# A change to a kernel

A Trainium2 kernel in raw Bass. Each change is traced through the code before it is run; then its result is given, and at the end why.

## The kernel

This version passes the check below. Parts that the changes do not touch are left out, as marked.

~~~python
import math
from contextlib import ExitStack
import concourse.bass as bass
from concourse import mybir
ALU = mybir.AluOpType
ACT = mybir.ActivationFunctionType
AXIS_FREE = mybir.AxisListType.X
F32 = mybir.dt.float32
F16 = mybir.dt.float16
BF16 = mybir.dt.bfloat16
I32 = mybir.dt.int32
I8 = mybir.dt.int8
F8 = mybir.dt.float8e4
REDUCE_MAX = bass.bass_isa.ReduceOp.max
P = 128
F = 256
FC = F // P
H = 4
DH = F // H
DV = DH + 1
PAIRS = H // 2
CHUNK = 256
KT = CHUNK // P
QG = 512
QT = QG // P
CLIP = 10.0
SCALE = float(DH) ** -0.5
RAW_CLIP = CLIP / SCALE
EXP_BIAS = CLIP - 6 * math.log(2.0)
SOURCE_BIAS = 12 * math.log(2.0)
EPS = 1e-5
SLOPE = 0.2
ONE_IN_F8 = 56.0
FACTORS = 4
MINUS_DST = 2
RATIO = 3
DMA = 16
def allocators(nc, ctx, phase):
    def sb(name, shape, dt):
        return ctx.enter_context(nc.sbuf_tensor(f"{phase}_{name}", shape, dt))
    def ps(name, shape, dt):
        return ctx.enter_context(nc.psum_tensor(f"{phase}_{name}", shape, dt))
    def sem(name):
        return ctx.enter_context(nc.semaphore(f"{phase}_{name}"))
    return sb, ps, sem
def hold(engine, semaphore, value, held):
    engine.wait_ge(semaphore, value)
    engine.sem_inc(held, 1)
class Scratch:
    def __init__(self, nc, B, N):
        NT = N // P
        self.q = nc.dram_tensor("q_split", [B, PAIRS, 2, P, N], F16, kind="Internal")
        self.k = nc.dram_tensor("k_split", [B, PAIRS, 2, P, N], F16, kind="Internal")
        self.v = nc.dram_tensor("v_split", [B, H, P, NT * 2 * DV], F16, kind="Internal")
        self.v32 = nc.dram_tensor("v_whole", [B, H, P, NT * DV], F32, kind="Internal")
        self.ctx = nc.dram_tensor("context", [B, N, F], F32, kind="Internal")
        self.x1 = nc.dram_tensor("x_layer1", [B, N, F], F32, kind="Internal")
        self.v1 = nc.dram_tensor("v1_ones", [B, H, P, NT * DV], F32, kind="Internal")
        self.e = nc.dram_tensor("edge_terms", [B, P, NT * 2 * H], F32, kind="Internal")
        self.src = nc.dram_tensor("src_rows", [B * H * NT, P], F32, kind="Internal")
        self.factors = nc.dram_tensor("factors", [B, H, P, FACTORS * NT], F32, kind="Internal")
# ... lines 62 to 76 left out
    def for_layer0(self, nc, ctx, N):
        sb, ps, sem = allocators(nc, ctx, "layer0")
        self.clip_mask = sb("clip_mask", [P, N // P, N], I8)
        self.wqT = sb("wqT", [P, FC, F], F32)
        self.wkT = sb("wkT", [P, FC, F], F32)
        self.wvT = sb("wvT", [P, FC, F], F32)
        self.bq = sb("bq", [P, PAIRS], F32)
        self.bk = sb("bk", [P, PAIRS], F32)
        self.bv = sb("bv", [P, F], F32)
    def for_layer1(self, nc, ctx, N):
        sb, ps, sem = allocators(nc, ctx, "layer1")
        self.no_edge = sb("no_edge", [P, N], I8)
# ... lines 89 to 106 left out
        def _(sp):
            for m, name in enumerate(("Wq", "Wk", "Wv", "Wo")):
                sp.dma_start(raw[:, m], w[name].rearrange("(c p) f -> p c f", p=P)).then_inc(raw_loaded, DMA)
            sp.dma_start(c.w1[:, :, 0:F], w["W"].rearrange("(c p) f -> p c f", p=P)).then_inc(w1_loaded, DMA)
            sp.dma_start(a_rows[:].rearrange("p s d -> p (s d)"), w["a"].partition_broadcast(P)).then_inc(w1_loaded, DMA)
            for dst, name in ((c.bv, "bv"), (c.bo, "bo"), (c.gamma, "gamma"), (c.beta, "beta")):
                sp.dma_start(dst[:], w[name].partition_broadcast(P)).then_inc(rows_loaded, DMA)
            with nc.allow_non_contiguous_dma(reason="two small bias columns"):
                for dst, name in ((c.bq, "bq"), (c.bk, "bk")):
                    sp.dma_start(dst[:], w[name].rearrange("(c p) -> p c", p=P)).then_inc(rows_loaded, DMA)
            hold(sp, rows_loaded, 6 * DMA, sp_held)
# ... lines 118 to 131 left out
        def _(pe):
            pe.wait_ge(raw_loaded, 4 * DMA)
            pe.wait_ge(ident_ready, 1)
            for m in range(4):
                for oc in range(FC):
                    for fc in range(FC):
                        mm = nc.tensor.transpose(turned[m][:, fc, oc * P:(oc + 1) * P],
                                                 raw[:, m, oc, fc * P:(fc + 1) * P], c.ident[:])
                mm.then_inc(turned_ready, 1)
        @block.scalar
        def _(act):
            for m, dst in enumerate((c.wqT, c.wkT, c.wvT, c.woT)):
                act.wait_ge(turned_ready, m + 1)
                nc.scalar.copy(dst[:], turned[m][:]).then_inc(copied, 1)
            act.wait_ge(copied, 4)
# ... lines 147 to 163 left out
def project_layer0(nc, c, s, x, adj, B, N):
    NT = N // P
    STEP = 512
    TT = STEP // P
    ITERATIONS = B * N // (2 * STEP)
    ROWS = NT // ITERATIONS
    assert ROWS * ITERATIONS == NT
    HALF = 8
    HALVES = NT // HALF
    x_steps = x.rearrange("b n f -> (b n) f").rearrange("(i t p) f -> i p t f", p=P, t=TT)
    adj_rows = adj.rearrange("(i p) j -> i p j", p=P)
    STEPS = N // STEP
# ... lines 176 to 214 left out
            def load_x(b, st):
                i = st % 2
                hold(sp, x_turned, STEPS * b + st, sp_held)
                at = x_steps[bass.ds(STEPS * b + st, 1)].rearrange("o p t f -> (o p) t f")
                sp.dma_start(x_in[i][:], at).then_inc(x_loaded[i], DMA)
            def load_adj(row):
                sp.dma_start(adj_in[:], adj_rows[bass.ds(row, 1)].rearrange("o p j -> (o p) j")
                             ).then_inc(adj_loaded, DMA)
# ... lines 223 to 274 left out
            def turn_x(n, i):
                n, i = n + i // 2, i % 2
                pe.wait_ge(x_loaded[i], DMA * (n + 1))
                if not (isinstance(n, int) and n == 0 and i == 0):
                    pe.wait_ge(xT_ready, 2 * n + i)
                for fc in range(FC):
                    for t in range(TT):
                        mm = nc.tensor.transpose(xT_ps[:, fc, t * P:(t + 1) * P],
                                                 x_in[i][:, t, fc * P:(fc + 1) * P], c.ident[:])
                mm.then_inc(x_turned, 1)
            def turn_masks(n, r, half):
                count = HALVES * (ROWS * n + r) + half
                pe.wait_ge(adj_coded, 1 + ROWS * n + r + 1)
                pe.wait_ge(mask_ready, 2 + 2 * count)
                for j in range(HALF):
                    col = (half * HALF + j) * P
                    mm = nc.tensor.transpose(code_ps[half % 2][:, j, :], code[:, col:col + P], c.ident16[:])
                mm.then_inc(mask_turned, 1)
# ... lines 293 to 323 left out
            def copy_x(n, i):
                n, i = n + i // 2, i % 2
                act.wait_ge(x_turned, 1 + 2 * n + i + 1)
                nc.scalar.copy(xT[i][:], xT_ps[:]).then_inc(xT_ready, 1)
# ... lines 328 to 349 left out
            def code_row(row):
                dve.wait_ge(adj_loaded, DMA * (row + 1))
                dve.wait_ge(mask_turned, HALVES * (row + 1))
                nc.vector.tensor_scalar(if_zero[:], adj_in[:], 0.0, -2 * RAW_CLIP, ALU.is_equal, ALU.mult
                                        ).then_inc(zeros_ready, 1)
                dve.wait_ge(zeros_ready, row + 1)
                nc.vector.scalar_tensor_tensor(out=code[:], in0=adj_in[:], scalar=0.0, in1=if_zero[:],
                                               op0=ALU.is_gt, op1=ALU.add).then_inc(adj_coded, 1)
            def keep_masks(row, half):
                dve.wait_ge(mask_turned, HALVES * (row + 1) + half + 1)
                tiles = slice(half * HALF, (half + 1) * HALF)
                nc.vector.tensor_scalar(c.clip_mask[:, tiles, bass.ds(row * P, P)], code_ps[half % 2][:],
                                        0.0, RAW_CLIP, ALU.min, ALU.add).then_inc(mask_ready, 1)
                nc.vector.tensor_scalar(c.edge_bytes[:, tiles, bass.ds(row * P, P)], code_ps[half % 2][:],
                                        0.0, ONE_IN_F8, ALU.is_gt, ALU.mult).then_inc(mask_ready, 1)
# ... lines 365 to 388 left out
def attend_layer0(nc, c, s, B, N):
    NQ, NCH = N // QG, N // CHUNK
    HEAD_UNITS = NQ * NCH
    BODY_UNITS = 2 * HEAD_UNITS
    PAIR_COUNT = B * PAIRS
    UNITS = BODY_UNITS * PAIR_COUNT
    GROUPS = 2 * NQ
    NT = N // P
    S_RING, P_RING, O_RING = 2, 8, 4
    AHEAD = 5
    EXP_AHEAD = 4
    MASK_AHEAD = 2
    assert BODY_UNITS % P_RING == 0 and NCH % O_RING == 0 and AHEAD < P_RING and PAIR_COUNT > 2
    with ExitStack() as ctx:
# ... lines 403 to 433 left out
        LEVELS = NCH.bit_length() - 1
        assert NCH == 1 << LEVELS and LEVELS >= 1
        def unit(u):
            return u // HEAD_UNITS, u % HEAD_UNITS // NCH, u % NCH
        SPLIT_BY = [("DVE", "Pool", "DVE", "Pool", "DVE", "PE", "Pool", "DVE",
                     "DVE", "Pool", "DVE", "Pool", "PE", "DVE", "PE", "DVE")[u % 16] for u in range(BODY_UNITS)]
        def rest_count(it, u):
            mine = [x == SPLIT_BY[u] for x in SPLIT_BY]
            ready = {"DVE": rest_dve, "Pool": rest_pool}[SPLIT_BY[u]]
            return ready, sum(mine) * it + sum(mine[:u + 1])
# ... lines 444 to 465 left out
            def store_group(b, h, g):
                hold(sp, context_ready, NQ * (H * b + h) + g + 1, sp_held)
                dst = s.ctx[bass.ds(b, 1), g * QG:(g + 1) * QG, h * DH:(h + 1) * DH]
                sp.dma_start(dst.rearrange("o (t p) d -> p (o t) d", p=P), context[g % 2][:]
                             ).then_inc(context_stored[g % 2], DMA)
            def batch(b, last):
                for h in range(H):
                    for g in range(NQ):
                        if g == 0 and not (last and h == H - 1):
                            load_head(b, h + 1)
                        store_group(b, h, g)
# ... lines 477 to 540 left out
            def exponentials(it, u):
                if u >= BODY_UNITS:
                    it, u = it + 1, u - BODY_UNITS
                act.wait_ge(masked, BODY_UNITS * it + u + 1)
                nc.scalar.activation(probs[u % P_RING][:], probs[u % P_RING][:], ACT.Exp, bias=c.exp_bias[:],
                                     scale=SCALE).then_inc(probs_ready, 1)
            def copy_sums(it, u):
                g = u // NCH
                if u % NCH == 0:
                    act.wait_ge(group_free, GROUPS * it + g + 1)
                act.wait_ge(probs_free, P_RING + BODY_UNITS * it + u + 1)
                nc.scalar.copy(sums[g % 2][:, u % NCH * QT:(u % NCH + 1) * QT, :], o_ps[u % O_RING][:, :, 0:DV]
                               ).then_inc(sums_free, 1)
# ... lines 554 to 565 left out
        def _(dve):
            LATE = 2
            def mask(it, u):
                if u >= BODY_UNITS:
                    it, u = it + 1, u - BODY_UNITS
                hh, g, j = unit(u)
                dve.wait_ge(scores_ready, BODY_UNITS * it + u + 1)
                dve.wait_ge(probs_free, BODY_UNITS * it + u + 1)
                nc.vector.scalar_tensor_tensor(
                    out=probs[u % P_RING][:], in0=s_ps[u % S_RING][:], scalar=-RAW_CLIP,
                    in1=c.clip_mask[:, KT * j:KT * (j + 1), g * QG:(g + 1) * QG],
                    op0=ALU.max, op1=ALU.min).then_inc(masked, 1)
            def take_rest(it, u):
                if SPLIT_BY[u] != "DVE":
                    return
                dve.wait_ge(probs_ready, BODY_UNITS * it + u + 1)
                p = probs[u % P_RING]
                nc.vector.tensor_tensor(rest[u % P_RING][:], p[:], p[:].bitcast(BF16)[:, :, 1::2], ALU.subtract
                                        ).then_inc(rest_dve, 1)
            def invert(it, g):
                dve.wait_ge(sums_free, O_RING + BODY_UNITS * it + NCH * (g + 1))
                nc.vector.reciprocal(inverse[g % 2][:], sums[g % 2][:, :, DH]).then_inc(inverse_ready, 1)
            def iteration(it, last):
                for u in range(BODY_UNITS):
# ... lines 590 to 593 left out
                    if u % NCH == LATE and g >= 0:
                        invert(it, g)
                    elif u % NCH == LATE and not (isinstance(it, int) and it == 0):
                        invert(it - 1, GROUPS - 1)
                if last:
# ... lines 599 to 606 left out
        def _(pool):
            def take_rest(it, u):
                if SPLIT_BY[u] != "Pool":
                    return
                pool.wait_ge(probs_ready, BODY_UNITS * it + u + 1)
                p = probs[u % P_RING]
                nc.gpsimd.tensor_tensor(rest[u % P_RING][:], p[:], p[:].bitcast(BF16)[:, :, 1::2], ALU.subtract
                                        ).then_inc(rest_pool, 1)
# ... lines 615 to 617 left out
                def scale():
                    pool.wait_ge(inverse_ready, count + 1)
                    if not (isinstance(count, int) and count == 0):
                        pool.wait_ge(context_ready, count)
                    nc.gpsimd.tensor_tensor(scaled[:], sums[i][:, :, 0:DH],
                                            inverse[i][:].unsqueeze(2).to_broadcast([P, NCH * QT, DH]), ALU.mult
                                            ).then_inc(group_free, 1)
# ... lines 625 to 639 left out
            def iteration(it, last):
                for u in range(BODY_UNITS):
                    take_rest(it, u)
                    g, place = u // NCH - 1, u % NCH - FIRST_STEP
                    if place < 0 or place > LEVELS or (g < 0 and isinstance(it, int) and it == 0):
                        continue
                    (group_steps(it, g) if g >= 0 else group_steps(it - 1, GROUPS - 1))[place]()
                if last:
                    for step in group_steps(it, GROUPS - 1):
                        step()
            FIRST_STEP = NCH - LEVELS - 1
# ... lines 651 to 655 left out
def finish_layer0(nc, c, s, x, B, N):
    NT = N // P
    TILES = NT // 2
    CHUNKS = TILES // 2
    V1 = F + 2 * H
    with ExitStack() as ctx:
# ... lines 662 to 701 left out
        STORES = 2
# ... lines 703 to 715 left out
            def store_x1(b, i):
                rows = slice(i * TILES * P, (i + 1) * TILES * P)
                hold(sp, out_ready, 2 * b + i + 1, sp_held)
                at = s.x1[bass.ds(b, 1), rows, :].rearrange("o (t p) f -> p (o t) f", p=P)
                sp.dma_start(at, x_out[i][:]).then_inc(x1_stored[i], DMA)
            def store_v1(b, i):
                hold(sp, v1_ready, 2 + TILES * (2 * b + i + 1), sp_held)
                at = s.v1[bass.ds(b, 1), :, :, i * TILES * DV:(i + 1) * TILES * DV]
                sp.dma_start(at.rearrange("o h p w -> p (o h) w"), v1[i][:].rearrange("p h t d -> p h (t d)")
                             ).then_inc(stored[i], DMA)
                at = s.e[bass.ds(b, 1), :, i * TILES * 2 * H:(i + 1) * TILES * 2 * H]
                sp.dma_start(at.rearrange("o p w -> (o p) w"), edge[i][:].rearrange("p t e -> p (t e)")
                             ).then_inc(stored[i], DMA)
# ... lines 729 to 733 left out
            def batch(b):
                load(b + 1, 0)
                store_x1(b, 0)
                if not isinstance(b, int):
                    store_v1(b - 1, 1)
                load(b + 1, 1)
                store_x1(b, 1)
                store_v1(b, 0)
# ... lines 742 to 758 left out
            def add_bo(b, i):
                b, i = b + i // 2, i % 2
                pool.wait_ge(loaded[i], DMA * (b + 1))
                if not (isinstance(b, int) and b == 0):
                    pool.wait_ge(dve_step, 2 * (2 * b + i) - 2)
                nc.gpsimd.tensor_tensor(x_res[i][:], x_in[i][:],
                                        c.bo[:].unsqueeze(1).to_broadcast([P, TILES, F]), ALU.add
                                        ).then_inc(biased, 1)
            def add_beta(b, i):
                b, i = b + i // 2, i % 2
                pool.wait_ge(x1_stored[i], DMA * (b + 1))
                if not (isinstance(b, int) and b == 0 and i == 0):
                    pool.wait_ge(out_turned, CHUNKS * (2 * b + i))
                nc.gpsimd.tensor_tensor(x_out[i][:], x_in[i][:],
                                        c.beta[:].unsqueeze(1).to_broadcast([P, TILES, F]), ALU.add
                                        ).then_inc(shifted, 1)
            def take_rstd(b, i, norm):
                count = 2 * (2 * b + i) + norm + 1
                pool.wait_ge(moments_ready[norm], 2 * b + i + 1)
                nc.gpsimd.tensor_tensor(var_eps[:, norm], moments[:, norm, :, 1], c.eps[:, 0:TILES], ALU.add
                                        ).then_inc(variance_ready, 1)
                pool.wait_ge(variance_ready, count)
                nc.gpsimd.tensor_tensor(rstd[:, norm], var_eps[:, norm], c.minus_half[:, 0:TILES], ALU.pow
                                        ).then_inc(rstd_ready[norm], 1)
            def half(b, i, bo=True, beta=True):
                take_rstd(b, i, 0)
                if beta:
                    add_beta(b, i + 1)
                take_rstd(b, i, 1)
                if bo:
                    add_bo(b, i + 2)
# ... lines 790 to 802 left out
                def turn(k):
                    if k >= 2:
                        pe.wait_ge(turned_copied, CHUNKS * half + k - 1)
                    for fc in range(FC):
                        for t in range(2):
                            mm = nc.tensor.transpose(turn_ps[k % 2][:, fc, t, :],
                                                     context[i][:, 2 * k + t, fc * P:(fc + 1) * P], c.ident[:])
                    mm.then_inc(turned, 1)
                def project(k):
                    pe.wait_ge(turned_copied, CHUNKS * half + k + 1)
                    if not (isinstance(half, int) and half == 0):
                        pe.wait_ge(added, CHUNKS * (half - 1) + k + 1)
                    for t in range(2):
                        for fc in range(FC):
                            mm = nc.tensor.matmul(o_ps[k][:, t, :], contextT[k % 2][:, fc, t, :],
                                                  c.woT[:, fc, :], start=fc == 0, stop=fc == FC - 1)
                    mm.then_inc(projected, 1)
# ... lines 820 to 855 left out
            def front(b, i):
                half = 2 * b + i
                for k in range(CHUNKS):
                    count = CHUNKS * half + k
                    act.wait_ge(turned, count + 1)
                    if not (isinstance(count, int) and count < 2):
                        act.wait_ge(projected, count - 1)
                    nc.scalar.copy(contextT[k % 2][:], turn_ps[k % 2][:]).then_inc(turned_copied, 1)
            def back(b, i):
                half = 2 * b + i
                for k in range(CHUNKS):
                    act.wait_ge(out_turned, CHUNKS * (half + 1) + k + 1)
                    nc.scalar.copy(outT[i][:, k], turn_ps[k % 2][:]).then_inc(out_copied, 1)
                act.wait_ge(stored[i], STORES * DMA * (b + 1))
                for t in range(TILES):
                    act.wait_ge(v1_projected, TILES * half + t + 1)
                    nc.scalar.copy(edge[i][:, t, :], v1_ps[t % 2][:, F:V1])
                    nc.scalar.copy(v1[i][:, :, t, 0:DH], v1_ps[t % 2][:, 0:F].rearrange("p (h d) -> p h d", h=H)
                                   ).then_inc(v1_ready, 1)
            act.wait_ge(ones_ready, 1)
            act.sem_inc(v1_ready, 2)
            front(0, 0)
            if B > 1:
                with act.Fori(0, B - 1) as b:
                    front(b, 1)
                    back(b, 0)
                    front(b + 1, 0)
                    back(b, 1)
            front(B - 1, 1)
            back(B - 1, 0)
            back(B - 1, 1)
        @block.vector
        def _(dve):
            def take_moments(half, norm, source):
                if norm == 0 and not (isinstance(half, int) and half == 0):
                    dve.wait_ge(moments_ready[1], half)
                for t in range(TILES):
                    last = nc.vector.bn_stats(stats[:, t, :], source[:, t, :])
                last.then_inc(stats_ready, 1)
                hold(dve, stats_ready, 2 * half + 1 + norm, held)
                for t in range(TILES):
                    last = nc.vector.bn_aggr(moments[:, norm, t, :], stats[:, t, :])
                last.then_inc(moments_ready[norm], 1)
            def residual(b, i):
                b, i = b + i // 2, i % 2
                half = 2 * b + i
                X = x_res[i]
                dve.wait_ge(biased, half + 1)
                for k in range(CHUNKS):
                    dve.wait_ge(projected, CHUNKS * half + k + 1)
                    nc.vector.tensor_tensor(X[:, 2 * k:2 * k + 2, :], o_ps[k][:], X[:, 2 * k:2 * k + 2, :],
                                            ALU.add).then_inc(added, 1)
                dve.wait_ge(added, CHUNKS * (half + 1))
                take_moments(half, 0, X)
            def first_norm(b, i):
                half = 2 * b + i
                X, G = x_res[i], x_out[i]
                dve.wait_ge(moments_ready[0], half + 1)
                for t in range(TILES):
                    last = nc.vector.scalar_tensor_tensor(
                        out=X[:, t, :], in0=X[:, t, :], scalar=moments[:, 0, t, 0:1], in1=c.gamma[:],
                        op0=ALU.subtract, op1=ALU.mult)
                last.then_inc(dve_step, 1)
                dve.wait_ge(dve_step, 2 * half + 1)
                dve.wait_ge(rstd_ready[0], half + 1)
                dve.wait_ge(shifted, half + 1)
                for t in range(TILES):
                    last = nc.vector.scalar_tensor_tensor(
                        out=G[:, t, :], in0=X[:, t, :], scalar=rstd[:, 0, t:t + 1], in1=G[:, t, :],
                        op0=ALU.mult, op1=ALU.add)
                last.then_inc(dve_step, 1)
                dve.wait_ge(dve_step, 2 * half + 2)
                take_moments(half, 1, G)
            def second_norm(b, i):
                half = 2 * b + i
                G = x_out[i]
                dve.wait_ge(moments_ready[1], half + 1)
                dve.wait_ge(rstd_ready[1], half + 1)
                for t in range(TILES):
                    last = nc.vector.tensor_scalar(G[:, t, :], G[:, t, :], moments[:, 1, t, 0:1],
                                                   rstd[:, 1, t:t + 1], ALU.subtract, ALU.mult)
                last.then_inc(out_ready, 1)
            residual(0, 0)
            with dve.Fori(0, B - 1) as b:
                for i in range(2):
                    first_norm(b, i)
                    second_norm(b, i)
                    residual(b, i + 1)
            first_norm(B - 1, 0)
            second_norm(B - 1, 0)
            residual(B - 1, 1)
            first_norm(B - 1, 1)
            second_norm(B - 1, 1)
def prepare_layer1(nc, c, s, B, N):
    NT = N // P
    COLS = B * H * NT
    BLOCKS = COLS // P
    MM = 512
    with ExitStack() as ctx:
        sb, ps, sem = allocators(nc, ctx, "prepare1")
        edge = sb("edge_all", [P, B, NT, 2 * H], F32)
        highest = sb("highest", [P, B, H], F32)
        top = sb("top", [P, B, H], F32)
        src = sb("src", [P, B, H, NT], F32)
        d = sb("d", [P, B, H, NT], F32)
        total = sb("s_plus", [P, B, H, NT], F32)
        above = sb("s_above", [P, B, H, NT], F32)
        factors = sb("factors", [P, B, H, FACTORS, NT], F32)
        rows = sb("src_rows_sb", [P, BLOCKS, P], F32)
        ones = sb("ones16", [P, P], BF16)
        rows_ps = ps("rows_ps", [P, BLOCKS, P], F32)
        degree = ps("degree", [P, N], F32)
        loaded = sem("edge_loaded")
        highest_ready = sem("highest_ready")
        top_ready = sem("top_ready")
        src_ready = sem("src_ready")
        dve_step = sem("dve_step")
        exponents_ready = sem("exponents_ready")
        exp_ready = sem("exp_ready")
        negated = sem("negated")
        ones_ready = sem("ones_ready")
        degree_ready = sem("degree_ready")
        rows_ready = sem("rows_ready")
        rows_copied = sem("rows_copied")
        no_edge_ready = sem("no_edge_ready")
        stored = sem("stored")
        sp_held = sem("sp_held")
        block = ctx.enter_context(nc.Block())
        @block.sync
        def _(sp):
            sp.dma_start(edge[:].rearrange("p b t e -> p b (t e)"), s.e[:, :, :].rearrange("b p w -> p b w")
                         ).then_inc(loaded, DMA)
            hold(sp, rows_copied, 1, sp_held)
            width = min(P, COLS)
            sp.dma_start(s.src[:, :].rearrange("(k p) w -> p k w", p=width), rows[0:width]).then_inc(stored, DMA)
            hold(sp, negated, 1, sp_held)
            hold(sp, exp_ready, 3, sp_held)
            for b in range(B):
                sp.dma_start(s.factors[b].rearrange("h p w -> p h w"),
                             factors[:, b].rearrange("p h k t -> p h (k t)")).then_inc(stored, DMA)
            hold(sp, stored, (B + 1) * DMA, sp_held)
        @block.gpsimd
        def _(pool):
            nc.gpsimd.memset(ones[:], 1.0).then_inc(ones_ready, 1)
            pool.wait_ge(highest_ready, 1)
            nc.gpsimd.partition_all_reduce(top[:].rearrange("p b h -> p (b h)"),
                                           highest[:].rearrange("p b h -> p (b h)"), P, REDUCE_MAX
                                           ).then_inc(top_ready, 1)
        @block.tensor
        def _(pe):
            pe.wait_ge(ones_ready, 1)
            for j in range(NT):
                for q in range(N // MM):
                    mm = nc.tensor.matmul(degree[:, q * MM:(q + 1) * MM], ones[:],
                                          c.edge_bytes[:, j, q * MM:(q + 1) * MM].bitcast(F8), start=j == 0, stop=j == NT - 1)
            mm.then_inc(degree_ready, 1)
            pe.wait_ge(src_ready, 1)
            for k in range(BLOCKS):
                mm = nc.tensor.transpose(rows_ps[:, k, :],
                                         src[:].rearrange("p b h t -> p (b h t)")[:, k * P:(k + 1) * P], c.ident[:])
            mm.then_inc(rows_ready, 1)
        @block.scalar
        def _(act):
            act.wait_ge(rows_ready, 1)
            nc.scalar.copy(rows[:], rows_ps[:]).then_inc(rows_copied, 1)
            act.wait_ge(exponents_ready, 1)
            for k, source, scale, bias in ((0, d[:], 1.0, c.source_bias[:]), (1, d[:], SLOPE, c.source_bias[:]),
                                           (RATIO, above[:], SLOPE - 1.0, 0.0)):
                nc.scalar.activation(factors[:, :, :, k, :].rearrange("p b h t -> p (b h) t"),
                                     source.rearrange("p b h t -> p (b h) t"), ACT.Exp, bias=bias, scale=scale
                                     ).then_inc(exp_ready, 1)
        @block.vector
        def _(dve):
            dve.wait_ge(loaded, DMA)
            dst = edge[:, :, :, H:2 * H].rearrange("p b t h -> p b h t")
            for b in range(B):
                last = nc.vector.tensor_reduce(highest[:, b], dst[:, b], AXIS_FREE, ALU.max)
            last.then_inc(highest_ready, 1)
            for b in range(B):
                last = nc.vector.tensor_copy(src[:, b], edge[:, b, :, 0:H].rearrange("p t h -> p h t"))
            last.then_inc(src_ready, 1)
            for b in range(B):
                last = nc.vector.tensor_scalar(factors[:, b, :, MINUS_DST, :], dst[:, b], -1.0, None, ALU.mult)
            last.then_inc(negated, 1)
            dve.wait_ge(top_ready, 1)
            dve.wait_ge(src_ready, 1)
            for b in range(B):
                at = top[:, b].unsqueeze(2).to_broadcast([P, H, NT])
                nc.vector.tensor_tensor(d[:, b], dst[:, b], at, ALU.subtract)
                last = nc.vector.tensor_tensor(total[:, b], src[:, b], at, ALU.add)
            last.then_inc(dve_step, 1)
            dve.wait_ge(dve_step, 1)
            nc.vector.tensor_scalar(above[:], total[:], 0.0, None, ALU.max).then_inc(exponents_ready, 1)
            dve.wait_ge(degree_ready, 1)
            nc.vector.tensor_scalar(c.no_edge[:], degree[:], 0.0, ONE_IN_F8, ALU.is_equal, ALU.mult).then_inc(no_edge_ready, 1)
            dve.wait_ge(no_edge_ready, 1)
def attend_layer1(nc, c, s, out, B, N):
    NT = N // P
    TH = NT // 2
    PAIR = 2
    UNITS = NT // PAIR
    BODY_UNITS = H * UNITS
    S_RING, G_RING = 4, 4
    EVICT_AT = G_RING - 2
    BANK_T = 3
    BANKS = -(-NT // BANK_T)
    PSUM_BANKS = 8
    WORDS = N // 4
    LEVELS = NT.bit_length() - 1
    PREP_STEPS = 5 + LEVELS
    assert BODY_UNITS % S_RING == 0 and BODY_UNITS % G_RING == 0 and H * BANKS % PSUM_BANKS == 0 and B > 2
    with ExitStack() as ctx:
        sb, ps, sem = allocators(nc, ctx, "attend1")
        src_row = [sb(f"src_row{i}", [P, N], F32) for i in range(2)]
        factors = [sb(f"factors{i}", [P, FACTORS, NT], F32) for i in range(H)]
        values = [sb(f"values{i}", [P, NT, DV], F32) for i in range(2)]
        product = sb("product", [P, 2, NT, DV], F32)
        high = [sb(f"high{i}", [P, 2, NT, DV], BF16) for i in range(2)]
        low = [sb(f"low{i}", [P, 2, NT, DV], F16) for i in range(2)]
        total = sb("total", [P, TH, DV], F32)
        total_high = [sb(f"total_high{i}", [P, DV], BF16) for i in range(2)]
        total_low = [sb(f"total_low{i}", [P, DV], F16) for i in range(2)]
        sign = [sb(f"sign{i}", [P, PAIR, N], I8) for i in range(S_RING)]
        positive = [sb(f"positive{i}", [P, PAIR, N], I8) for i in range(G_RING)]
        negative = [sb(f"negative{i}", [P, PAIR, N], I8) for i in range(G_RING)]
        sums = [sb(f"sums{i}", [P, NT, DV], F32) for i in range(2)]
        inverse = sb("inverse", [P, NT], F32)
        hidden = sb("hidden", [P, NT, F], F32)
        x1 = [sb(f"x1_{k}", [P, TH, F], F32) for k in range(2)]
        work = [sb(f"work{k}", [P, TH, F], F32) for k in range(2)]
        stats = [sb(f"stats{k}", [P, TH, 6], F32) for k in range(2)]
        moments = [sb(f"moments{k}", [P, TH, 2], F32) for k in range(2)]
        var_eps = [sb(f"var_eps{k}", [P, TH], F32) for k in range(2)]
        rstd = [sb(f"rstd{k}", [P, TH], F32) for k in range(2)]
        shift = [sb(f"shift{k}", [P, TH], F32) for k in range(2)]
        acc = [ps(f"acc{k}", [P, BANK_T, 2, DV], F32) for k in range(PSUM_BANKS)]
        src_loaded = [sem(f"src_loaded{i}") for i in range(2)]
        head_loaded = [sem(f"head_loaded{i}") for i in range(2)]
        x1_loaded = [sem(f"x1_loaded{k}") for k in range(2)]
        prep_step = sem("prep_step")
        split_ready = sem("split_ready")
        sign_ready = sem("sign_ready")
        positive_ready = sem("positive_ready")
        negative_ready = sem("negative_ready")
        matrices_free = sem("matrices_free")
        bank_summed = sem("bank_summed")
        banks_evicted = sem("banks_evicted")
        negatives_scaled = sem("negatives_scaled")
        inverse_ready = sem("inverse_ready")
        group_ready = sem("group_ready")
        exp_ready = sem("exp_ready")
        x1_added = sem("x1_added")
        mid_ready = sem("mid_ready")
        stats_ready = sem("stats_ready")
        moments_ready = sem("moments_ready")
        variance_ready = sem("variance_ready")
        held = sem("held")
        rstd_ready = sem("rstd_ready")
        shift_ready = sem("shift_ready")
        normed = sem("normed")
        stored = [sem(f"out_stored{k}") for k in range(2)]
        sp_held = sem("sp_held")
        pe_held = sem("pe_held")
        block = ctx.enter_context(nc.Block())
        def bank_tiles(k):
            return slice(k * BANK_T, min((k + 1) * BANK_T, NT))
        def loads_of(b, h):
            return H // 2 * b + h // 2 + 1
        @block.sync
        def _(sp):
            def load_head(b, h):
                head = H * b + h
                bb, hh = (b, h) if h < H else (b + 1, h - H)
                i = hh % 2
                counted = isinstance(head, int)
                if not (counted and head < 2):
                    hold(sp, split_ready, head - 1, sp_held)
                at = s.v1[bass.ds(bb, 1), hh].rearrange("o p w -> (o p) w")
                sp.dma_start(values[i][:].rearrange("p t d -> p (t d)"), at).then_inc(head_loaded[i], DMA)
                if not (counted and head < H):
                    hold(sp, banks_evicted, PSUM_BANKS + BANKS * (head - H + 1), sp_held)
                at = s.factors[bass.ds(bb, 1), hh].rearrange("o p w -> (o p) w")
                sp.dma_start(factors[hh][:].rearrange("p k t -> p (k t)"), at).then_inc(head_loaded[i], DMA)
                if not (counted and head < 2):
                    hold(sp, sign_ready, NT * (head - 1), sp_held)
                at = s.src[bass.ds(head * NT, NT), :].rearrange("t p -> (t p)").partition_broadcast(P)
                sp.dma_start(src_row[i][:], at).then_inc(src_loaded[i], DMA)
            def half_of(t, b, k):
                return t[bass.ds(b, 1), k * TH * P:(k + 1) * TH * P, :].rearrange("o (t p) f -> p (o t) f", p=P)
            def load_x1(b, k):
                if not (isinstance(b, int) and b == 0):
                    hold(sp, normed, 2 * b + k + 1, sp_held)
                sp.dma_start(x1[k][:], half_of(s.x1, b, k)).then_inc(x1_loaded[k], DMA)
            def store_out(b, k):
                hold(sp, normed, 2 + 2 * b + k + 1, sp_held)
                sp.dma_start(half_of(out, b, k), work[k][:]).then_inc(stored[k], DMA)
            def batch(b, first=False, last=False):
                for h in range(H):
                    if not (last and h == H - 1):
                        load_head(b, h + 1)
                    if h == H - 1 and not first:
                        for k in range(2):
                            store_out(b - 1, k)
                            load_x1(b, k)
            for k in range(2):
                sp.sem_inc(stored[k], DMA)
            load_head(0, 0)
            for k in range(2):
                load_x1(0, k)
            batch(0, first=True)
            with sp.Fori(1, B - 1) as b:
                batch(b)
            batch(B - 1, last=True)
            for k in range(2):
                store_out(B - 1, k)
            for k in range(2):
                hold(sp, stored[k], DMA * (B + 1), sp_held)
        @block.gpsimd
        def _(pool):
            def take_rstd(b, k):
                pool.wait_ge(moments_ready, 2 + 2 * b + k + 1)
                nc.gpsimd.tensor_tensor(var_eps[k][:], moments[k][:, :, 1], c.eps[:, 0:TH], ALU.add
                                        ).then_inc(variance_ready, 1)
                pool.wait_ge(variance_ready, 2 * b + k + 1)
                nc.gpsimd.tensor_tensor(rstd[k][:], var_eps[k][:], c.minus_half[:, 0:TH], ALU.pow
                                        ).then_inc(rstd_ready, 1)
            with pool.Fori(0, B) as b:
                for k in range(2):
                    take_rstd(b, k)
        @block.tensor
        def _(pe):
            def unit(b, u):
                h, q = u // UNITS, u % UNITS
                i = h % 2
                if q == 0:
                    hold(pe, split_ready, H * b + h + 1, pe_held)
                hold(pe, negative_ready, BODY_UNITS * b + u + 1, pe_held)
                matrices = (positive[u % G_RING][:].bitcast(F8), negative[u % G_RING][:].bitcast(F8))
                for t in range(NT):
                    bank = BANKS * h + t // BANK_T
                    to = acc[bank % PSUM_BANKS][:, t % BANK_T].rearrange("p s d -> p (s d)")
                    cols = slice(t * P, (t + 1) * P)
                    first = q == 0 and t % BANK_T == 0
                    if first:
                        hold(pe, banks_evicted, H * BANKS * b + bank + 1, pe_held)
                    for j2 in range(PAIR):
                        j = PAIR * q + j2
                        for side in range(2):
                            for part in (high[i], low[i]):
                                mm = nc.tensor.matmul(to[:, side * DV:(side + 1) * DV], matrices[side][:, j2, cols],
                                                      part[:, side, j, :], start=first, stop=False,
                                                      skip_group_check=True)
                                first = False
                    if t == NT - 1:
                        mm.then_inc(matrices_free, 1)
                    if q == UNITS - 1:
                        ends = t == NT - 1 or t % BANK_T == BANK_T - 1
                        for part, totals in enumerate((total_high, total_low)):
                            mm = nc.tensor.matmul(to[:, 0:DV], c.no_edge[:, cols].bitcast(F8), totals[i][:],
                                                  start=False, stop=part == 1 and ends, skip_group_check=True)
                        if ends:
                            mm.then_inc(bank_summed, 1)
            pe.sem_inc(matrices_free, G_RING)
            with pe.Fori(0, B) as b:
                for u in range(BODY_UNITS):
                    unit(b, u)
        EXP_AFTER = (UNITS, UNITS + 2)
        @block.scalar
        def _(act):
            def take_sign(b, u, j2):
                h, q = u // UNITS, u % UNITS
                if q == 0 and j2 == 0:
                    act.wait_ge(src_loaded[h % 2], DMA * loads_of(b, h))
                    act.wait_ge(head_loaded[h % 2], 2 * DMA * loads_of(b, h))
                if j2 == 0 and not (isinstance(b, int) and b == 0 and u < S_RING):
                    act.wait_ge(positive_ready, BODY_UNITS * b + u - S_RING + 1)
                j = PAIR * q + j2
                nc.scalar.activation(sign[u % S_RING][:, j2, :], src_row[h % 2][:], ACT.Sign,
                                     bias=factors[h][:, MINUS_DST, j:j + 1], scale=-1.0).then_inc(sign_ready, 1)
            def exponential(b, k):
                act.wait_ge(group_ready, H * (b + 1))
                act.wait_ge(stored[k], DMA * (b + 1))
                nc.scalar.activation(work[k][:], hidden[:, k * TH:(k + 1) * TH], ACT.Exp).then_inc(exp_ready, 1)
            def norm(b, k, t):
                if t == 0:
                    act.wait_ge(shift_ready, 2 + 2 * b + k + 1)
                mm = nc.scalar.activation(work[k][:, t, :], x1[k][:, t, :], ACT.Identity,
                                          bias=shift[k][:, t:t + 1], scale=rstd[k][:, t:t + 1])
                if t == TH - 1:
                    mm.then_inc(normed, 1)
            def batch(b, first=False):
                for u in range(BODY_UNITS):
                    h, q = u // UNITS, u % UNITS
                    for j2 in range(PAIR):
                        take_sign(b, u, j2)
                        if h == H - 1 and not first:
                            t = PAIR * q + j2
                            norm(b - 1, t // TH, t % TH)
                    if u in EXP_AFTER and not first:
                        exponential(b - 1, EXP_AFTER.index(u))
            batch(0, first=True)
            with act.Fori(1, B) as b:
                batch(b)
            for k in range(2):
                exponential(B - 1, k)
            for k in range(2):
                for t in range(TH):
                    norm(B - 1, k, t)
        @block.vector
        def _(dve):
            def words(t):
                return t.rearrange("p a n -> p (a n)").bitcast(I32)
            def edges(u):
                q = u % UNITS
                return words(c.edge_bytes[:, PAIR * q:PAIR * (q + 1), :])
            def take_positive(b, u):
                dve.wait_ge(sign_ready, PAIR * (BODY_UNITS * b + u + 1))
                dve.wait_ge(matrices_free, BODY_UNITS * b + u + 1)
                nc.vector.tensor_tensor(words(positive[u % G_RING][:]), words(sign[u % S_RING][:]), edges(u),
                                        ALU.bitwise_and).then_inc(positive_ready, 1)
            def take_negative(b, u):
                dve.wait_ge(positive_ready, BODY_UNITS * b + u + 1)
                nc.vector.tensor_tensor(words(negative[u % G_RING][:]), words(positive[u % G_RING][:]), edges(u),
                                        ALU.bitwise_xor).then_inc(negative_ready, 1)
            def multiply(b, h, side):
                head = H * b + h
                i = h % 2
                if side == 0:
                    dve.wait_ge(head_loaded[i], 2 * DMA * loads_of(b, h))
                    if not (isinstance(head, int) and head < 2):
                        dve.wait_ge(matrices_free, G_RING + UNITS * (head - 1))
                factor = factors[h][:, side, :].unsqueeze(2).to_broadcast([P, NT, DV])
                if side == 0 and not (isinstance(head, int) and head == 0):
                    dve.wait_ge(prep_step, PREP_STEPS * (head - 1) + 4)
                nc.vector.tensor_tensor(product[:, side], values[i][:], factor, ALU.mult).then_inc(prep_step, 1)
            def take_high(b, h):
                dve.wait_ge(prep_step, PREP_STEPS * (H * b + h) + 2)
                nc.vector.tensor_copy(high[h % 2][:], product[:]).then_inc(prep_step, 1)
            def take_low(b, h):
                dve.wait_ge(prep_step, PREP_STEPS * (H * b + h) + 3)
                nc.vector.tensor_tensor(low[h % 2][:], product[:], high[h % 2][:], ALU.subtract
                                        ).then_inc(prep_step, 1)
            def add_values(b, h, level):
                width = TH >> level
                if level == 0:
                    pairs = values[h % 2][:, 0:width, :], values[h % 2][:, width:2 * width, :]
                else:
                    dve.wait_ge(prep_step, PREP_STEPS * (H * b + h) + 4 + level)
                    pairs = total[:, 0:width, :], total[:, width:2 * width, :]
                nc.vector.tensor_tensor(total[:, 0:width, :], *pairs, ALU.add).then_inc(prep_step, 1)
            def split_total(b, h, part):
                head = H * b + h
                i = h % 2
                dve.wait_ge(prep_step, PREP_STEPS * head + 4 + LEVELS + part)
                if part == 0:
                    nc.vector.tensor_copy(total_high[i][:], total[:, 0, :]).then_inc(prep_step, 1)
                else:
                    nc.vector.tensor_tensor(total_low[i][:], total[:, 0, :], total_high[i][:], ALU.subtract
                                            ).then_inc(split_ready, 1)
            def scale_bank(b, h, k):
                head = H * b + h
                i = h % 2
                if k == 0 and not (isinstance(head, int) and head < 2):
                    dve.wait_ge(group_ready, head - 1)
                dve.wait_ge(bank_summed, BANKS * head + k + 1)
                tiles = bank_tiles(k)
                count = tiles.stop - tiles.start
                factor = factors[h][:, RATIO, tiles].unsqueeze(2).to_broadcast([P, count, DV])
                nc.vector.tensor_tensor(sums[i][:, tiles], acc[(BANKS * h + k) % PSUM_BANKS][:, 0:count, 1], factor,
                                        ALU.mult).then_inc(negatives_scaled, 1)
            def add_bank(b, h, k):
                i = h % 2
                dve.wait_ge(negatives_scaled, BANKS * (H * b + h) + k + 1)
                tiles = bank_tiles(k)
                nc.vector.tensor_tensor(sums[i][:, tiles],
                                        acc[(BANKS * h + k) % PSUM_BANKS][:, 0:tiles.stop - tiles.start, 0],
                                        sums[i][:, tiles], ALU.add).then_inc(banks_evicted, 1)
            def invert(b, h):
                head = H * b + h
                dve.wait_ge(banks_evicted, PSUM_BANKS + BANKS * (head + 1))
                if not (isinstance(head, int) and head == 0):
                    dve.wait_ge(group_ready, head)
                nc.vector.reciprocal(inverse[:], sums[h % 2][:, :, DH]).then_inc(inverse_ready, 1)
            def divide(b, h):
                if h == 0 and not (isinstance(b, int) and b == 0):
                    dve.wait_ge(mid_ready, 2 * b)
                dve.wait_ge(inverse_ready, H * b + h + 1)
                nc.vector.tensor_tensor(hidden[:, :, h * DH:(h + 1) * DH], sums[h % 2][:, :, 0:DH],
                                        inverse[:].unsqueeze(2).to_broadcast([P, NT, DH]), ALU.mult
                                        ).then_inc(group_ready, 1)
            def add_x1(b, k):
                dve.wait_ge(exp_ready, 2 * b + k + 1)
                dve.wait_ge(x1_loaded[k], DMA * (b + 1))
                nc.vector.scalar_tensor_tensor(out=work[k][:], in0=work[k][:], scalar=1.0, in1=x1[k][:], op0=ALU.min,
                                               op1=ALU.add).then_inc(x1_added, 1)
            def add_positive(b, k):
                dve.wait_ge(x1_added, 2 * b + k + 1)
                part = hidden[:, k * TH:(k + 1) * TH]
                nc.vector.scalar_tensor_tensor(out=x1[k][:], in0=part, scalar=0.0, in1=work[k][:], op0=ALU.max,
                                               op1=ALU.add).then_inc(mid_ready, 1)
            def take_stats(b, k, part):
                if part == 0:
                    dve.wait_ge(mid_ready, 2 * b + k + 1)
                    dve.wait_ge(moments_ready, 2 * b + k + 1)
                for t in range(part * TH // 2, (part + 1) * TH // 2):
                    last = nc.vector.bn_stats(stats[k][:, t, :], x1[k][:, t, :])
                if part == 1:
                    last.then_inc(stats_ready, 1)
            def take_moments(b, k):
                hold(dve, stats_ready, 2 * b + k + 1, held)
                hold(dve, shift_ready, 2 * b + k + 1, held)
                for t in range(TH):
                    last = nc.vector.bn_aggr(moments[k][:, t, :], stats[k][:, t, :])
                last.then_inc(moments_ready, 1)
            def take_shift(b, k):
                dve.wait_ge(rstd_ready, 2 * b + k + 1)
                dve.wait_ge(normed, 2 * b + k + 1)
                nc.vector.scalar_tensor_tensor(out=shift[k][:], in0=moments[k][:, :, 0], scalar=-1.0, in1=rstd[k][:],
                                               op0=ALU.mult, op1=ALU.mult).then_inc(shift_ready, 1)
            def finish_head(b, h, q):
                if q == EVICT_AT:
                    for k in range(BANKS):
                        scale_bank(b, h, k)
                        if k > 0:
                            add_bank(b, h, k - 1)
                    add_bank(b, h, BANKS - 1)
                elif q == EVICT_AT + 1:
                    invert(b, h)
                elif q == EVICT_AT + 2:
                    divide(b, h)
            def prepare_head(b, h, q):
                if q in (1, 2):
                    multiply(b, h, q - 1)
                elif q == EVICT_AT + 1:
                    take_high(b, h)
                elif q == EVICT_AT + 2:
                    take_low(b, h)
                elif q == UNITS - 2:
                    add_values(b, h, 0)
                    add_values(b, h, 1)
                elif q == UNITS - 1:
                    for level in range(2, LEVELS):
                        add_values(b, h, level)
                    for part in range(2):
                        split_total(b, h, part)
            def finish_batch(b, h, q):
                at = UNITS * h + q - UNITS
                if at in (1, 2):
                    (add_x1, add_positive)[at - 1](b, 0)
                elif at == 4:
                    add_x1(b, 1)
                    add_positive(b, 1)
                elif 6 <= at < 10:
                    take_stats(b, (at - 6) // 2, at % 2)
                elif at == 10:
                    for k in range(2):
                        take_moments(b, k)
                elif at == 12:
                    for k in range(2):
                        take_shift(b, k)
            def extras(b, u, first, last):
                h, q = u // UNITS, u % UNITS
                if not first:
                    finish_batch(b - 1, h, q)
                if h > 0:
                    finish_head(b, h - 1, q)
                elif not first:
                    finish_head(b - 1, H - 1, q)
                if h < H - 1:
                    prepare_head(b, h + 1, q)
                elif not last:
                    prepare_head(b + 1, 0, q)
            def batch(b, first=False, last=False):
                for u in range(BODY_UNITS):
                    take_positive(b, u)
                    if u > 0:
                        take_negative(b, u - 1)
                        extras(b, u - 1, first, last)
                take_negative(b, BODY_UNITS - 1)
                extras(b, BODY_UNITS - 1, first, last)
            dve.sem_inc(banks_evicted, PSUM_BANKS)
            for semaphore in (moments_ready, shift_ready, normed):
                dve.sem_inc(semaphore, 2)
            for q in range(UNITS):
                prepare_head(0, 0, q)
            batch(0, first=True)
            with dve.Fori(1, B - 1) as b:
                batch(b)
            batch(B - 1, last=True)
            for q in range(EVICT_AT, UNITS):
                finish_head(B - 1, H - 1, q)
            for k in range(2):
                add_x1(B - 1, k)
                add_positive(B - 1, k)
                for part in range(2):
                    take_stats(B - 1, k, part)
                take_moments(B - 1, k)
                take_shift(B - 1, k)
def program(nc, x, adj, weights, out):
    B, N, _ = x.shape
    s = Scratch(nc, B, N)
    with ExitStack() as ctx:
        c = Constants(nc, ctx, x.shape[1])
        with ExitStack() as layer0:
            c.for_layer0(nc, layer0, N)
            prepare_weights(nc, c, weights)
            project_layer0(nc, c, s, x, adj, B, N)
            attend_layer0(nc, c, s, B, N)
        c.for_layer1(nc, ctx, N)
        finish_layer0(nc, c, s, x, B, N)
        prepare_layer1(nc, c, s, B, N)
        attend_layer1(nc, c, s, out, B, N)
_WEIGHTS = {"Wq": "L0_gnn_Wq", "bq": "L0_gnn_bq", "Wk": "L0_gnn_Wk", "bk": "L0_gnn_bk", "Wv": "L0_gnn_Wv",
            "bv": "L0_gnn_bv", "Wo": "L0_gnn_Wo", "bo": "L0_gnn_bo", "gamma": "L0_gnn_gamma",
            "beta": "L0_gnn_beta", "W": "L1_gnn_W", "a": "L1_gnn_a"}
def kernel(**inputs):
    import numpy as np
    from concourse import bacc
    from concourse.bass_utils import run_bass_kernel_spmd
    nc = bacc.Bacc("TRN2", target_bir_lowering=False, num_devices=1)
    arrays, aps = {}, {}
    for name in ("x", "adj", *_WEIGHTS.values()):
        a = np.ascontiguousarray(inputs[name])
        arrays[f"in_{name}"] = a
        aps[name] = nc.dram_tensor(f"in_{name}", a.shape, mybir.dt.from_np(a.dtype), kind="ExternalInput").ap()
    out = nc.dram_tensor("out", aps["x"].shape, F32, kind="ExternalOutput").ap()
    program(nc, aps["x"], aps["adj"], {short: aps[name] for short, name in _WEIGHTS.items()}, out)
    r = run_bass_kernel_spmd(nc, [arrays], core_ids=[0])
    return r.results[0]["out"]
~~~

## The check

Each version is built for the chip and then run in the instruction-level simulator with its race detector on. The run must end, and the outputs must be finite and agree with the reference within bounds. A version can fail by a data race, a semaphore race, a deadlock, NaN or inf, wrong values, a read of memory that it has not written, or a refusal by the build. The simulator fills memory that was never written with NaN and refuses most reads of bytes that still belong to an earlier tile. The race detector takes semaphore waits and drains, with what follows from them, as order. Queue order serves between TensorE's matmuls and transposes, except in the row-tile case below; on another engine it does not order a compute instruction's write after an earlier compute instruction's read, whatever the distance. It also counts as data races, when nothing orders them, two engines on one PSUM bank and 32-partition quadrant, reads included; two matmuls from different row tiles of one tiling mode into one bank and quadrant; and two Pool instructions in which different Q7 cores both read or both write the same 16 partitions, the cores being counted from each operand's start partition. A wait on an engine's compute instruction covers its earlier compute instructions. Most reads of SBUF or PSUM bytes last written under another tensor's name are refused, padding included.

## Change 1, to the kernel above

~~~diff
--- before.py
+++ after.py
@@ -1056,7 +1056,7 @@
     UNITS = NT // PAIR
     BODY_UNITS = H * UNITS
     S_RING, G_RING = 4, 4
-    EVICT_AT = G_RING - 2
+    EVICT_AT = G_RING - 3
     BANK_T = 3
     BANKS = -(-NT // BANK_T)
     PSUM_BANKS = 8
@@ -1379,16 +1379,16 @@
                         if k > 0:
                             add_bank(b, h, k - 1)
                     add_bank(b, h, BANKS - 1)
-                elif q == EVICT_AT + 1:
+                elif q == EVICT_AT + 2:
                     invert(b, h)
-                elif q == EVICT_AT + 2:
+                elif q == EVICT_AT + 3:
                     divide(b, h)
             def prepare_head(b, h, q):
-                if q in (1, 2):
-                    multiply(b, h, q - 1)
-                elif q == EVICT_AT + 1:
+                if q in (2, 3):
+                    multiply(b, h, q - 2)
+                elif q == 4:
                     take_high(b, h)
-                elif q == EVICT_AT + 2:
+                elif q == 5:
                     take_low(b, h)
                 elif q == UNITS - 2:
                     add_values(b, h, 0)
~~~

### Trace

1. The diff by hunk.
 - Hunk 1: `EVICT_AT` goes from 2 to 1 (`G_RING - 3`). It is read by `finish_head`, the tail `range(EVICT_AT, UNITS)` and, before the change, `prepare_head`.
 - Hunk 2a: `invert` is at `EVICT_AT + 2` = 3 and `divide` at `EVICT_AT + 3` = 4. These touch `sums`, `inverse`, `hidden`, `inverse_ready`, `group_ready`.
 - Hunk 2b: the two `multiply` calls go from q 1, 2 to q 2, 3; `take_high` from 3 to 4; `take_low` from 4 to 5. These touch `product`, `high`, `low`, `prep_step`. No shape or allocation changes.

2. Constants. The sizes are not printed; N = 2048 is taken as the working case. NT = 16, UNITS = 8, BODY_UNITS = 32, BANKS = 6 and H*BANKS = 24, divisible by 8. LEVELS = 4 and PREP_STEPS = 9. Inverting at q = 3 and dividing at q = 4 match the old positions (2+1, 2+2). So only the evictions come earlier, and the products come one step later.

3. Does every prepare step still run once, in order? By q: 2 `multiply(0)`, 3 `multiply(1)`, 4 high, 5 low, 6 adds 0 and 1, 7 adds 2 and 3 plus both splits. `prep_step` reaches 1, 2, 3, 4, 5, 6, 7, 8, 9 in that sequence. `take_high` waits 9*head+2, `take_low` 9*head+3, level 1 waits 9*head+5, and `split_total` waits 9*head+8 and +9. All counts agree. The preamble `for q in range(UNITS)` visits all eight values.

4. Can the earlier eviction deadlock? In head h, `extras` for q = 1 follows `take_positive` of unit 8h+2 and `take_negative` of 8h+1. `scale_bank(h-1, k)` waits `bank_summed` 6(h-1)+k+1, raised during unit 8h-1. PE needs `negative_ready` 8h for that unit, already issued. The `banks_evicted` hold exists only where `first = q == 0 and ...`, so the last unit needs no new eviction. `take_positive` of 8h+2 asks `matrices_free` 8h+3, meaning 8h-1 units finished, again before the blocked head. For h = 1 the waits are bank_summed 1 to 6 after unit 7; for batch b, h = 0 they concern unit 32b-1. No cycle.

5. Can DVE read a bank that PE is writing? Head 1 starts with banks 6 and 7, then index 8 is physical bank 0. PE holds `banks_evicted` 9 there; eight were preset, so `add_bank(0)` has completed, and its wait on `negatives_scaled` covers the scale too. Index 11 needs 12, after bank 3. In a middle head 5 (b=1, h=1), PE starts at index 24+6 = 30 and holds 31, i.e. 23 evictions. Index 22 was the bank's former user, so it is out. In the last unit `bank_summed` is on the final no-edge matmul of each bank. The bank × quadrant rule of the Trainium skill's PSUM page is met by these waits.

6. Are `sums` overwritten before `divide` has read them? At head h, `scale_bank(h-1, 0)` waits `group_ready` h-2, the divide of head h-3, which used the same parity. That divide was issued at q = 4 of head h-2. Closed by `dve.wait_ge(group_ready, head - 1)`. `invert` waits `banks_evicted` 8+6*(head+1) and `group_ready` head, so both `sums` and `inverse` are ordered.

7. Are `high` and `low` rewritten while PE reads them? `multiply` side 0 waits `matrices_free` 4+8*(head-1), all units of head-2, whose last split-part matmul carries the increment. The last tile's no-edge matmuls come after it but, beside `no_edge`, read only `total_high`/`total_low`. Those are rewritten at q = 7, after the q = 1 wait on `bank_summed` for that old head. `product` is protected by `prep_step` 9*(head-1)+4.

8. Is `total` rewritten too soon at q = 6? Its former reader raises `split_ready`, which PE holds before the current head. `take_positive` of 8h+7 waits for unit 8h+3, so that increment has happened. This chain does not move.

9. Loads. `values` reloads on `split_ready` head-1, after both multiplies of head-2. `factors` reloads on the eviction of head-H, later than its multiplies. Both first products now occur later, which only gives the loads slack. SP's `normed` hold for the previous batch is fed by `norm` under h = 3, before the next batch's head 1 is wanted.

10. Exponentials. ACT waits `group_ready` H*b after u = 8; the divide is still at q = 4 of head 0. The tail runs q = 1, 3, 4 and finishes the last head before `add_x1`; q = 2 and 5 to 7 do nothing.

11. No fault was found. The riskiest new access is the earlier read of `acc` in `scale_bank`, closed by `dve.wait_ge(bank_summed, BANKS * head + k + 1)` and, on PE's side, by the `banks_evicted` hold. The forecast is a pass.

Verdict before the run: it passes the check (chance of passing: 95 in 100).

### Result

The version passed the check. It also gave the right result on a Trainium2 chip.

## Why change 1 passed

A near version deadlocked:

~~~text
DeadlockException: Deadlock detected!
simulate(): machine quiescent with 8 timeline(s) still parked — deadlock:
  Core 0: DVE waits for an instruction of its own.
  The program has branches, so an instruction said to be still to come may never run.
  Core 0: DVE is stuck at I-14779 (EventSemaphore, just before kernel.py:1343): attend1_mid_ready (Sem213) is 1 and must be >= 2. DVE I-14747 (TensorScalarPtr, kernel.py:1354) adds 1 on each pass of its loop, and DVE is stuck in that loop at I-14779; 5 more instructions would add to it.
[cut]
~~~

From that version to this one:

~~~diff
--- before.py
+++ after.py
@@ -1380,7 +1380,7 @@
                             add_bank(b, h, k - 1)
                     add_bank(b, h, BANKS - 1)
-                elif q == EVICT_AT + 1:
+                elif q == EVICT_AT + 2:
                     invert(b, h)
-                elif q == EVICT_AT + 2:
+                elif q == EVICT_AT + 3:
                     divide(b, h)
             def prepare_head(b, h, q):
~~~

The easiest place to break was `divide(b, 0)`. In a later batch it rewrites `hidden` only after `dve.wait_ge(mid_ready, 2 * b)`. `mid_ready` is raised by `add_positive`, which stands on the same DVE queue, so the raising instruction must be issued first.

For head 0, `finish_head` runs under h = 1, where `at = UNITS * h + q - UNITS` equals q. `add_positive(b, 0)` comes at 2 and `add_positive(b, 1)` at 4. Here `elif q == EVICT_AT + 3:` puts the divide at q = 1 + 3 = 4, and `extras` calls `finish_batch(b - 1, h, q)` before `finish_head(b, h - 1, q)`. The second increment therefore precedes the wait.

The near version has `EVICT_AT + 2` for the divide, which is q = 3. In batch 1 only the first increment has been issued, while the wait asks for 2. The message says this: `attend1_mid_ready` "is 1 and must be >= 2", and "DVE waits for an instruction of its own". The stuck wait is likely the one in `divide`, and the TensorScalarPtr likely `add_positive`. The deciding rule, a wait placed ahead of its own queue's increment, comes from the code and the message.

The trace in hindsight. The forecast was right. The step that decided it is step 2: invert and divide stay at q = 3 and q = 4, recounted as 1 + 2 and 1 + 3. That fact preserves the order, but the trace never names the `mid_ready` wait in `divide`. Its deadlock check in step 4 covers only the evictions, and step 10 follows `group_ready` alone, so the narrowest margin was left unexamined.

Step 2 guesses N = 2048, and the counts of steps 3 to 10 rest on it. The pass settles the doubts on bank reuse, `sums`, `product` and `total` for the checker. The right result on the chip supports them there without proving each order.

To carry over. When steps of a statically interleaved queue are moved, list each wait whose increments come from that same queue, and check at the first batch or loop trip where it applies that enough increments are issued before it, including the call order within one slot.
